# Combine phase: token layer norm moved to `bn_stats` on the vector engine, with the normalisation applied by the scalar engine

A Trainium2 kernel in raw Bass, reviewed for correctness before it was run.

## The reference

~~~python
import numpy as np
import jax
import jax.numpy as jnp
def _softmax(x, axis=-1):
    return jax.nn.softmax(x, axis=axis)
def _gelu(x):
    return jax.nn.gelu(x, approximate=True)
def _silu(x):
    return jax.nn.silu(x)
def _sigmoid(x):
    return jax.nn.sigmoid(x)
def _layernorm(x, axis=-1, eps=1e-5):
    m = jnp.mean(x, axis=axis, keepdims=True)
    v = jnp.var(x, axis=axis, keepdims=True)
    return (x - m) / jnp.sqrt(v + eps)
def _scatter_add(tgt, idx, src, axis=0):
    return tgt.at[idx].add(src)
def _segment_sum(src, seg, n):
    return jax.ops.segment_sum(src, seg, n)
kernel_name = 'mk_metaformer_d1_conv_nhwc128_9d13c5'
def setup_inputs(seed: int = 0):
    np.random.seed(seed)
    _w = jnp.asarray
    def _rec_inputs():
        import jax
        import jax.numpy as jnp
        _gk = jax.random.key(seed)
        x = -0.0003929 + 0.9999 * jax.random.normal(jax.random.fold_in(_gk, 1), (4, 256, 128, 128), jnp.float32)
        return x
    x = _rec_inputs()
    def _L0_conv_setup():
        import jax, jax.numpy as jnp
        import numpy as np
        C = 256
        NH = 16
        HD = C // NH
        H = 128
        W = 128
        N = 4
        D = float(np.sqrt(C))
        def _conv1x1(w, x):
            return jnp.einsum('oc,nchw->nohw', w, x)
        key = jax.random.key(seed)
        ks = jax.random.split(key, 12)
        u = lambda k, s: jax.random.uniform(k, s, jnp.float32, 0.1, 0.9)
        nrm = lambda k, s: jax.random.normal(k, s, jnp.float32) * 0.02
        return {'x': jax.random.normal(ks[0], (N, C, H, W), jnp.float32), 'wq': nrm(ks[1], (C, C)), 'wk': nrm(ks[2], (C, C)), 'wv': nrm(ks[3], (C, C)), 'wo': nrm(ks[4], (C, C)), 'rq': u(ks[5], (NH, HD, W, W)), 'rk': u(ks[6], (NH, HD, W, W)), 'rv': u(ks[7], (NH, HD, W, W)), 'Gq': u(ks[8], (NH, 1, 1, 1)), 'Gk': u(ks[9], (NH, 1, 1, 1)), 'Gv1': u(ks[10], (NH, 1, 1, 1)), 'Gv2': u(ks[11], (NH, 1, 1, 1))}
    _L0_conv_all = _L0_conv_setup()
    _L0_conv_in = {k: v for k, v in _L0_conv_all.items() if k in ('wq', 'wk', 'wv', 'wo', 'rq', 'rk', 'rv', 'Gq', 'Gk', 'Gv1', 'Gv2', )}
    del _L0_conv_all
    def _L0_ffn_setup():
        import jax, jax.numpy as jnp
        import numpy as np
        B, S, D, E, H, O, K = (512, 2048, 128, 64, 512, 128, 8)
        key = jax.random.key(seed)
        k0, k1, k2, k3 = jax.random.split(key, 4)
        x = jax.random.normal(k0, (B, S, D), dtype=jnp.float32)
        gate_w = jax.random.normal(k1, (E, D), dtype=jnp.float32) * (1.0 / np.sqrt(D))
        gate_b = jnp.zeros((E,), dtype=jnp.float32)
        weight1 = jax.random.uniform(k2, (E, D + 1, H), dtype=jnp.float32, minval=-1.0, maxval=1.0) * (1.0 / np.sqrt(D + 1))
        weight2 = jax.random.uniform(k3, (E, H + 1, O), dtype=jnp.float32, minval=-1.0, maxval=1.0) * (1.0 / np.sqrt(H + 1))
        return {'x': x, 'gate_w': gate_w, 'gate_b': gate_b, 'weight1': weight1, 'weight2': weight2}
    _L0_ffn_all = _L0_ffn_setup()
    _L0_ffn_in = {k: v for k, v in _L0_ffn_all.items() if k in ('gate_w', 'gate_b', 'weight1', 'weight2', )}
    del _L0_ffn_all
    return {
        "x": x,
        "L0_conv_wq": _L0_conv_in["wq"],
        "L0_conv_wk": _L0_conv_in["wk"],
        "L0_conv_wv": _L0_conv_in["wv"],
        "L0_conv_wo": _L0_conv_in["wo"],
        "L0_conv_rq": _L0_conv_in["rq"],
        "L0_conv_rk": _L0_conv_in["rk"],
        "L0_conv_rv": _L0_conv_in["rv"],
        "L0_conv_Gq": _L0_conv_in["Gq"],
        "L0_conv_Gk": _L0_conv_in["Gk"],
        "L0_conv_Gv1": _L0_conv_in["Gv1"],
        "L0_conv_Gv2": _L0_conv_in["Gv2"],
        "L0_ffn_gate_w": _L0_ffn_in["gate_w"],
        "L0_ffn_gate_b": _L0_ffn_in["gate_b"],
        "L0_ffn_weight1": _L0_ffn_in["weight1"],
        "L0_ffn_weight2": _L0_ffn_in["weight2"],
    }
def reference(x, L0_conv_wq, L0_conv_wk, L0_conv_wv, L0_conv_wo, L0_conv_rq, L0_conv_rk, L0_conv_rv, L0_conv_Gq, L0_conv_Gk, L0_conv_Gv1, L0_conv_Gv2, L0_ffn_gate_w, L0_ffn_gate_b, L0_ffn_weight1, L0_ffn_weight2):
    import jax
    import jax.numpy as jnp
    def _L0_conv_ref(x, wq, wk, wv, wo, rq, rk, rv, Gq, Gk, Gv1, Gv2):
        import jax, jax.numpy as jnp
        import numpy as np
        C = 256
        NH = 16
        HD = C // NH
        H = 128
        W = 128
        N = 4
        D = float(np.sqrt(C))
        def _conv1x1(w, x):
            return jnp.einsum('oc,nchw->nohw', w, x)
        n = x.shape[0]
        q = _conv1x1(wq, x).reshape(n, NH, HD, H, W)
        k = _conv1x1(wk, x).reshape(n, NH, HD, H, W)
        v = _conv1x1(wv, x).reshape(n, NH, HD, H, W)
        qk = jnp.einsum('nhcij,nhciw->nhijw', q, k) / D
        qrq = jnp.einsum('nhcij,chjw->nhijw', q, rq) / D
        krk = jnp.einsum('nhcij,chjw->nhijw', k, rk) / D
        weight = jax.nn.softmax(qk + Gq * qrq + Gk * krk, axis=3)
        out = jnp.einsum('nhijw,nhciw->nhcij', weight, Gv1 * v) + jnp.einsum('nhijw,chjw->nhcij', weight, Gv2 * rv)
        out = out.reshape(n, C, H, W)
        return _conv1x1(wo, out)
    def _L0_ffn_ref(x, gate_w, gate_b, weight1, weight2):
        import jax, jax.numpy as jnp
        import numpy as np
        B, S, D, E, H, O, K = (512, 2048, 128, 64, 512, 128, 8)
        Bn, Sn, Dn = x.shape
        logits = jnp.einsum('bsd,ed->bse', x, gate_w) + gate_b
        probs = jax.nn.softmax(logits, axis=1)
        vals, idx = jax.lax.top_k(probs.transpose(0, 2, 1), K)
        topv = vals.transpose(0, 2, 1)
        topi = idx.transpose(0, 2, 1)
        flat_idx = topi.reshape(Bn, K * E)
        gathered = jnp.take_along_axis(x, flat_idx[:, :, None], axis=1)
        gathered = gathered.reshape(Bn, K, E, Dn)
        pooled = jnp.einsum('bked,bke->bed', gathered, topv)
        ones = jnp.ones((E, Bn, 1), dtype=x.dtype)
        h = jnp.concatenate([pooled.transpose(1, 0, 2), ones], axis=-1)
        h = jax.nn.gelu(jnp.einsum('ebd,edh->ebh', h, weight1), approximate=False)
        h = jnp.concatenate([h, ones], axis=-1)
        out = jnp.einsum('ebh,eho->ebo', h, weight2)
        out = out.transpose(1, 0, 2)
        weighted = jnp.einsum('beo,bke->bkeo', out, topv).reshape(Bn, K * E, O)
        outputs = jnp.zeros((Bn, Sn, O), dtype=x.dtype)
        outputs = outputs.at[jnp.arange(Bn)[:, None], flat_idx].add(weighted)
        return outputs
    def _gn(v, G=32, eps=1e-5):
        B_, H_, W_, C_ = v.shape
        g = v.reshape(B_, H_, W_, G, C_ // G)
        m = jnp.mean(g, axis=(1, 2, 4), keepdims=True)
        s = jnp.var(g, axis=(1, 2, 4), keepdims=True)
        return ((g - m) / jnp.sqrt(s + eps)).reshape(v.shape)
    def _ln_c(v, eps=1e-6):
        m = jnp.mean(v, axis=-1, keepdims=True)
        s = jnp.var(v, axis=-1, keepdims=True)
        return (v - m) / jnp.sqrt(s + eps)
    def _ln_t(v, eps=1e-5):
        m = jnp.mean(v, axis=-1, keepdims=True)
        s = jnp.var(v, axis=-1, keepdims=True)
        return (v - m) / jnp.sqrt(s + eps)
    def _to_tokens(v):
        B_, H_, W_, C_ = v.shape
        return v.reshape(B_, H_ * W_, C_)
    def _from_tokens(t, like):
        return t.reshape(like.shape)
    x = x + _L0_conv_ref(_ln_c(x), L0_conv_wq, L0_conv_wk, L0_conv_wv, L0_conv_wo, L0_conv_rq, L0_conv_rk, L0_conv_rv, L0_conv_Gq, L0_conv_Gk, L0_conv_Gv1, L0_conv_Gv2)
    t = _to_tokens(x)
    t = t + _L0_ffn_ref(_ln_t(t), L0_ffn_gate_w, L0_ffn_gate_b, L0_ffn_weight1, L0_ffn_weight2)
    x = _from_tokens(t, x)
    return x
_drawn_inputs = setup_inputs
def setup_inputs(seed=0):
    import zlib
    import numpy as np
    out = dict(_drawn_inputs(seed))
    spreads = {'L0_ffn_gate_b': (0.0, 0.1)}
    factors = {'L0_conv_wq': 8.0,
     'L0_conv_wk': 8.0,
     'L0_conv_wv': 8.0,
     'L0_conv_rq': 8.0,
     'L0_conv_rk': 8.0,
     'L0_conv_rv': 8.0,
     'L0_conv_Gq': 8.0,
     'L0_conv_Gk': 8.0,
     'L0_conv_Gv1': 8.0,
     'L0_ffn_gate_w': 8.0,
     'L0_ffn_weight1': 8.0,
     'L0_ffn_weight2': 8.0}
    for name, (base, spread) in spreads.items():
        noise = np.random.default_rng([zlib.crc32(name.encode()), seed]).standard_normal(out[name].shape)
        drawn = base * np.exp(spread * noise) if base else spread * noise
        out[name] = jnp.asarray(drawn.astype(out[name].dtype))
    for name, factor in factors.items():
        out[name] = (out[name] * factor).astype(out[name].dtype)
    return out
~~~

## The kernel before

This version passed the check below.

Parts that the change does not touch are left out, as marked.

~~~python
from contextlib import ExitStack
import concourse.bass as bass
from concourse import mybir
P = 128
ALU = mybir.AluOpType
ACT = mybir.ActivationFunctionType
BF16 = mybir.dt.bfloat16
F32 = mybir.dt.float32
U32 = mybir.dt.uint32
AX_X = mybir.AxisListType.X
N, C, H, W = 4, 256, 128, 128
NH = 16
HD = C // NH
PIX = H * W
CHALF = C // P
EXPERTS, TOPK, HID = 64, 8, 512
CONV_EPS, TOKEN_EPS = 1e-6, 1e-5
ROOT = float(C) ** -0.25
BANK = 512
LARGEST = 3.4e38
class Scope:
    def __init__(self, nc, ctx, phase):
        self.nc, self.ctx, self.phase = nc, ctx, phase
    def sb(self, name, shape, dt=F32):
        return self.ctx.enter_context(self.nc.sbuf_tensor(f"{self.phase}_{name}", shape, dt))
    def ps(self, name, shape, dt=F32):
        return self.ctx.enter_context(self.nc.psum_tensor(f"{self.phase}_{name}", shape, dt))
    def sem(self, name):
        return self.ctx.enter_context(self.nc.semaphore(f"{self.phase}_{name}"))
# ... lines 30 to 34 left out
def prepare(nc, d):
    with ExitStack() as ctx:
# ... lines 37 to 87 left out
        def _(dve):
# ... lines 89 to 93 left out
            for a in range(CHALF):
                dve.tensor_scalar(w_in[:, 2, a], w_in[:, 2, a], gain_v[:, a:a + 1], None, ALU.mult).then_inc(w_scaled, 1)
            for m in range(2):
                dve.tensor_scalar(w_in[:, m], w_in[:, m], ROOT, None, ALU.mult).then_inc(w_scaled, 1)
            dve.tensor_scalar(gain_r[:, :], gain_r[:, :], ROOT, None, ALU.mult).then_inc(w_scaled, 1)
            for b in range(8):
                m, a = b // 2, b % 2
# ... lines 101 to 135 left out
ROWS = 8
CHUNK = ROWS * W
NCHUNK = N * PIX // CHUNK
GROUPS = CHALF * ROWS
G = 4
PAIR = 2
class LayerNorm:
    TICKS = 8
    def __init__(self, s, eps):
# ... lines 145 to 148 left out
        self.tick, self.squared, self.rooted = s.sem("ln_tick"), s.sem("ln_squared"), s.sem("ln_rooted")
    def mean_of(self, dve, x, k):
        tick, base = self.tick, self.TICKS * k
        dve.tensor_reduce(self.t[:, :], x, AX_X, ALU.add).then_inc(tick, 1)
        dve.wait_ge(tick, base + 1)
        dve.tensor_scalar(self.mean[:, :], self.t[:, :], -1.0 / W, None, ALU.mult).then_inc(tick, 1)
    def centre(self, dve, x, k):
        tick, base = self.tick, self.TICKS * k
        dve.wait_ge(tick, base + 2)
        return dve.tensor_tensor(self.xc[:, :, :], x, self.mean[:, :].unsqueeze(2).broadcast_to([P, GROUPS, W]), ALU.add)
    def square(self, act, centred, count):
        act.wait_ge(centred, count)
        act.activation(self.sq[:, :, :], self.xc[:, :, :], ACT.Square).then_inc(self.squared, 1)
    def variance(self, dve, k):
        tick, base = self.tick, self.TICKS * k
        dve.wait_ge(self.squared, k + 1)
        dve.tensor_reduce(self.t[:, :], self.sq[:, :, :], AX_X, ALU.add).then_inc(tick, 1)
        dve.wait_ge(tick, base + 3)
        dve.tensor_scalar(self.var[:, :], self.t[:, :], 1.0 / W, self.eps, ALU.mult, ALU.add).then_inc(tick, 1)
    def root(self, act, k):
        act.wait_ge(self.tick, self.TICKS * k + 4)
        act.activation(self.std[:, :], self.var[:, :], ACT.Sqrt).then_inc(self.rooted, 1)
    def scale(self, dve, out, k):
        tick, base = self.tick, self.TICKS * k
        dve.wait_ge(self.rooted, k + 1)
        dve.reciprocal(self.inv[:, :], self.std[:, :]).then_inc(tick, 1)
        dve.wait_ge(tick, base + 5)
        dve.tensor_tensor(self.t[:, :], self.inv[:, :], self.inv[:, :], ALU.mult).then_inc(tick, 1)
        dve.wait_ge(tick, base + 6)
        dve.scalar_tensor_tensor(out=self.t[:, :], in0=self.t[:, :], scalar=-0.5, in1=self.var[:, :], op0=ALU.mult, op1=ALU.mult).then_inc(tick, 1)
        dve.wait_ge(tick, base + 7)
        dve.scalar_tensor_tensor(out=self.inv[:, :], in0=self.t[:, :], scalar=1.5, in1=self.inv[:, :], op0=ALU.add, op1=ALU.mult).then_inc(tick, 1)
        dve.wait_ge(tick, base + 8)
        return dve.tensor_tensor(out, self.xc[:, :, :], self.inv[:, :].unsqueeze(2).broadcast_to([P, GROUPS, W]), ALU.mult)
# ... lines 183 to 190 left out
def project(nc, d):
    with ExitStack() as ctx:
        s = Scope(nc, ctx, "proj")
        TILES = 8
# ... lines 195 to 213 left out
        def _(sp):
# ... lines 215 to 219 left out
            with sp.Fori(0, N) as n:
                with sp.Fori(0, H // ROWS // 2) as i:
                    for u in range(2):
                        k = n * (H // ROWS) + i * 2 + u
                        sp.wait_ge(centred, k + 1)
                        for a in range(CHALF):
                            sp.dma_start(x[u][:, a * ROWS:(a + 1) * ROWS, :].rearrange("c i w -> c (i w)"),
                                         x_in[bass.ds(n, 1), :, a, bass.ds((i * 2 + u) * CHUNK, CHUNK)].rearrange("n c x -> (n c) x")).then_inc(x_loaded[u], 16)
        @block.vector
        def _(dve):
            dve.sem_inc(v_done, 8)
            def body(k, u, first, last):
                def normalise(m, v):
                    dve.wait_ge(x_loaded[v], 16 * m + 32 - 16 * v)
                    ln.mean_of(dve, x[v][:, :, :], m)
                    ln.centre(dve, x[v][:, :, :], m).then_inc(centred, 1)
                    ln.variance(dve, m)
                    dve.wait_ge(v_done, 4 * m + 4)
                    ln.scale(dve, xn[v][:, :, :].rearrange("c a (i w) -> c (a i) w", w=W), m).then_inc(xn_ready, 1)
                if first:
                    normalise(0, 0)
# ... lines 241 to 244 left out
        def _(act):
# ... lines 246 to 250 left out
            def body(k, u, first, last):
# ... lines 252 to 257 left out
                def store(m, v):
                    act.wait_ge(qk_read, TILES * m + TILES + 4)
                    act.dma_start(d["qk"][:, bass.ds(m * CHUNK, CHUNK)].rearrange("(t o) x -> o t x", t=4), qk_out[v][:, :, :]).then_inc(stored[v], 16)
                    act.wait_ge(v_read, 4 * m + 8)
                    act.dma_start(d["v_t"][:, :, bass.ds(m * ROWS, ROWS), :].rearrange("h w i c -> w h (i c)"),
                                  v_out[v][:, :, :, :].rearrange("w h i c -> w h (i c)")).then_inc(v_stored[v], 16)
                if first:
                    ln.square(act, centred, 3)
                    ln.root(act, 0)
                act.wait_ge(stored[u], 8 * k - 8 * u + 16)
                for j in range(TILES):
# ... lines 269 to 274 left out
                    if j == 2 and not last:
                        ln.square(act, centred, k + 4)
                    if j == 4:
                        value(0)
                        value(1)
                    if j == 5 and not last:
                        ln.root(act, k + 1)
                value(2)
                value(3)
# ... lines 284 to 311 left out
IU = 64
HU = H // IU
UPH = N * HU
UNITS = NH * UPH
BUFS = 4
JG = W // G
JB = BANK // IU
ROUNDS = 2 * JG // JB
PR = 8
PIECES = IU // PR
HR = PR // 2
HALVES = IU // HR
FILLS = IU // 16
HROWS = IU // 2
JT = JG // 2
STORES_G = JG // JT
STORES_R = W // JT
QUARTERS = JG // JB
TURN = 6 * BUFS
def attend(nc, d):
    with ExitStack() as ctx:
# ... lines 333 to 335 left out
        qk = [s.sb(f"qk{b}", [P, IU // PAIR, JG, PAIR]) for b in range(2)]
        own = [s.sb(f"own{b}", [P, 2, ROWS // PAIR, W, PAIR]) for b in range(2)]
        rv = s.sb("rv", [P, W, HD])
        vt = [s.sb(f"vt{a}", [P, HROWS, HD]) for a in range(2)]
# ... lines 340 to 351 left out
        rel_done, own_done, rel_read, begun, added = (s.sem(n) for n in ("rel_done", "own_done", "rel_read", "begun", "added"))
        exped, summed, inverted, normed = (s.sem(n) for n in ("exped", "summed", "inverted", "normed"))
        v_done, r_done, v_read, r_read = (s.sem(n) for n in ("v_done", "r_done", "v_read", "r_read"))
        cleared = s.sem("cleared")
# ... lines 356 to 358 left out
        def row_of(p, r):
            return HROWS * (p // (PIECES // 2)) + ROWS * (2 * (p % 2) + r // HR) + HR * (p % (PIECES // 2) // 2) + r % HR
        def piece(tile, p):
            first = row_of(p, 0) - row_of(p, 0) % (2 * ROWS)
            at = HR * (p % (PIECES // 2) // 2)
            if len(tile.shape) == 2:
                return tile[:, first:first + 2 * ROWS].rearrange("w (x r) -> w x r", x=2)[:, :, at:at + HR]
            return tile[:, first:first + 2 * ROWS, :].rearrange("w (x r) j -> w x r j", x=2)[:, :, at:at + HR, :]
        def later(eng, semaphore, value):
            if not (isinstance(value, int) and value <= 0):
# ... lines 369 to 578 left out
        def _(act):
# ... lines 580 to 587 left out
            def exp_half(u, v, p):
                act.wait_ge(added, HALVES * u + p + 1)
                for r in range(HR):
                    i = row_of(p // 2, p % 2 * HR + r)
                    last = act.activation(scores[v % BUFS][:, i, :], scores[v % BUFS][:, i, :], ACT.Exp, bias=negmax[v % BUFS][:, i:i + 1], scale=-1.0)
                last.then_inc(exped, 1)
            def read_r(u, b):
# ... lines 595 to 620 left out
        def _(dve):
            def sums_of(u, v, k):
                dve.wait_ge(exped, HALVES * u + 2 * k + 2)
                dve.tensor_reduce(piece(total[v], k), piece(scores[v], k), AX_X, ALU.add).then_inc(summed, 1)
                dve.wait_ge(summed, PIECES * u + k + 1)
                dve.reciprocal(piece(inverse[v], k), piece(total[v], k)).then_inc(inverted, 1)
            def read_v(u, b):
                dve.wait_ge(v_done, FILLS * u + b + 1)
# ... lines 629 to 631 left out
            def add_and_largest(u, v, p):
                dve.wait_ge(own_done, PIECES * u + p + 1)
                if p == 0:
                    dve.wait_ge(rel_read, ROUNDS * u + ROUNDS)
                dve.sem_inc(begun, 1)
                for r in range(PR):
                    i = row_of(p, r)
                    last = dve.tensor_tensor_reduce(out=scores[v][:, i, :], in0=ps[:, 2 * (p % 2) + r // HR, (r % HR) * W:(r % HR + 1) * W], in1=scores[v][:, i, :],
                                                    scale=-1.0, scalar=LARGEST, op0=ALU.add, op1=ALU.min, accum_out=negmax[v][:, i:i + 1])
                    if r % HR == HR - 1:
                        last.then_inc(added, 1)
            BEHIND = 2
# ... lines 644 to 662 left out
        def _(pool):
            def scale_relative(h, a):
                part = slice(a * JB, (a + 1) * JB)
                pool.wait_ge(rs_loaded[a], 128 * h + 128)
                pool.wait_ge(gain_loaded, 128 * h + 128)
                pool.tensor_tensor(rs[:, part, :], rs[:, part, :], gain[:, :].unsqueeze(2).broadcast_to([P, JB, W]), ALU.mult).then_inc(rs_ready[a], 1)
            def normalise(u, v, p):
                pool.wait_ge(inverted, PIECES * u + p + 1)
                pool.tensor_tensor(piece(scores[v], p), piece(scores[v], p), piece(inverse[v], p).unsqueeze(3).broadcast_to([P, 2, HR, W]),
                                   ALU.mult).then_inc(normed, 1)
            def head(h, last):
                for k in range(UPH):
                    for p in range(PIECES):
                        if k == UPH - 2 and not last and p % 2 == 1:
                            scale_relative(h + 1, p // 2)
                        normalise(UPH * h + k, k % BUFS, p)
            for a in range(QUARTERS):
                scale_relative(0, a)
            with pool.Fori(0, NH - 1) as h:
                head(h, False)
            head(NH - 1, True)
def combine(nc, d):
    with ExitStack() as ctx:
        s = Scope(nc, ctx, "comb")
        PER = H // ROWS
        sum_v = [s.sb(f"sum_v{u}", [P, CHALF, CHUNK]) for u in range(2)]
        sum_r = [s.sb(f"sum_r{u}", [P, CHALF, STORES_R, ROWS, JT]) for u in range(2)]
        x = [s.sb(f"x{u}", [P, CHALF, CHUNK]) for u in range(2)]
        att = [s.sb(f"att{u}", [P, CHALF, CHUNK]) for u in range(2)]
        x1 = [s.sb(f"x1{u}", [P, CHALF, CHUNK]) for u in range(2)]
        tn = [s.sb(f"tn{u}", [P, GROUPS, W]) for u in range(2)]
        tnt = s.sb("tnt", [P, 4, BANK])
        logits = s.sb("logits", [P, P, H])
        wo = s.sb("wo", [P, CHALF, C])
        gate = s.sb("gate", [EXPERTS, W])
        gate_t = s.sb("gate_t", [P, EXPERTS])
        gate_b = s.sb("gate_b", [P, 1])
        ident = s.sb("ident", [P, P])
        top = s.sb("top", [P, TOPK])
        top_at = s.sb("top_at", [P, TOPK], U32)
        neg = s.sb("neg", [P, 1])
        expsum = s.sb("expsum", [P, 1])
        y_ps = s.ps("y_ps", [P, 4, BANK])
        t_ps = s.ps("t_ps", [P, 2, BANK])
        l_ps = s.ps("l_ps", [P, 2, BANK])
        ln = LayerNorm(s, TOKEN_EPS)
        consts_loaded, ident_zero, ident_ready, gate_turned, gate_ready = (s.sem(n) for n in ("consts_loaded", "ident_zero", "ident_ready", "gate_turned", "gate_ready"))
        loaded = [s.sem(f"loaded{u}") for u in range(2)]
        att_ready, y_done, x1_ready, centred, tn_ready = (s.sem(n) for n in ("att_ready", "y_done", "x1_ready", "centred", "tn_ready"))
        turned, tnt_ready, l_done, l_ready = (s.sem(n) for n in ("turned", "tnt_ready", "l_done", "l_ready"))
        x1_stored = [s.sem(f"x1_stored{u}") for u in range(2)]
        cleared, topped, found, negated, summed, cand_stored = (s.sem(n) for n in ("cleared", "topped", "found", "negated", "summed", "cand_stored"))
        block = ctx.enter_context(nc.Block())
        x_in, x1_out = (d[n].rearrange("n (a c) i w -> n c a (i w)", a=CHALF) for n in ("x", "out"))
        DMAS = 2 + 2 + 2
        def images(eng, body, after=None):
            with eng.Fori(0, N) as n:
                body(n * PER, 0, 0)
                body(n * PER + 1, 1, 1)
                with eng.Fori(1, PER // 2 - 1) as i:
                    for u in range(2):
                        body(n * PER + 2 * i + u, u, 2)
                body(n * PER + PER - 2, 0, PER - 2)
                body(n * PER + PER - 1, 1, PER - 1)
                if after:
                    after(n)
        @block.sync
        def _(sp):
            sp.dma_start(wo[:, :, :], d["w_t"][3].rearrange("(a c) o -> c a o", a=CHALF)).then_inc(consts_loaded, 16)
            sp.dma_start(gate[:, :], d["gate_w"]).then_inc(consts_loaded, 16)
            for a in range(CHALF):
                sp.dma_start(gate_b[a * EXPERTS:(a + 1) * EXPERTS, :], d["gate_b"].rearrange("(e z) -> e z", z=1)).then_inc(consts_loaded, 16)
            with sp.Fori(0, N) as n:
                with sp.Fori(0, PER // 2) as i:
                    for u in range(2):
                        at = 2 * i + u
                        k = n * PER + at
                        sp.wait_ge(att_ready, 2 * k + 2)
                        for a in range(CHALF):
                            sp.dma_start(sum_v[u][:, a, :], d["att_v"].rearrange("n (a c) x -> n a c x", a=CHALF)[bass.ds(n, 1), a, :, bass.ds(at * CHUNK, CHUNK)]
                                         .rearrange("n c x -> (n c) x")).then_inc(loaded[u], 16)
                            sp.dma_start(sum_r[u][:, a].rearrange("c g i j -> c g (i j)"),
                                         d["att_r"].rearrange("n (a c) g i j -> n a c g (i j)", a=CHALF)[bass.ds(n, 1), a, :, :, bass.ds(at * ROWS * JT, ROWS * JT)]
                                         .rearrange("n c g x -> (n c) g x")).then_inc(loaded[u], 16)
                        sp.wait_ge(x1_ready, 4 * k + 4)
                        for a in range(CHALF):
                            sp.dma_start(x[u][:, a, :], x_in[bass.ds(n, 1), :, a, bass.ds(at * CHUNK, CHUNK)]
                                         .rearrange("n c x -> (n c) x")).then_inc(loaded[u], 16)
        @block.gpsimd
        def _(pool):
            make_identity(pool, ident, ident_zero, ident_ready)
            pool.sem_inc(att_ready, 4)
            with pool.Fori(0, N * PER // 2) as i:
                for u in range(2):
                    k = 2 * i + u
                    pool.wait_ge(loaded[u], i * 16 * DMAS + 16 * DMAS)
                    pool.wait_ge(y_done, 4 * k + 4)
                    for a in range(CHALF):
                        pool.tensor_tensor(att[u][:, a, :].rearrange("c (i g j) -> c i g j", i=ROWS, g=STORES_R),
                                           sum_v[u][:, a, :].rearrange("c (i g j) -> c i g j", i=ROWS, g=STORES_R),
                                           sum_r[u][:, a].rearrange("c g i j -> c i g j"), ALU.add).then_inc(att_ready, 1)
        @block.tensor
        def _(pe):
            pe.sem_inc(y_done, 8)
            pe.wait_ge(ident_ready, 1)
            pe.wait_ge(consts_loaded, 64)
            pe.transpose(t_ps[:, 0, 0:EXPERTS], gate[:, :], ident[0:EXPERTS, 0:EXPERTS]).then_inc(gate_turned, 1)
            pe.wait_ge(gate_ready, 1)
            def project_out(k, u):
                pe.wait_ge(att_ready, 2 * k + 6)
                for b in range(4):
                    sub, o = b // 2, b % 2
                    pe.wait_ge(x1_ready, 4 * k + b + 5)
                    for a in range(CHALF):
                        last = pe.matmul(y_ps[:, b], wo[:, a, o * P:(o + 1) * P], att[u][:, a, sub * BANK:(sub + 1) * BANK],
                                         start=a == 0, stop=a == CHALF - 1)
                    last.then_inc(y_done, 1)
            def body(k, u, place):
                if place == 0:
                    project_out(k, 0)
                    project_out(k + 1, 1)
                if place < PER - 2:
                    project_out(k + 2, u)
                pe.wait_ge(tn_ready, k + 1)
                for q in range(4):
                    pe.wait_ge(tnt_ready, 4 * k + q + 1)
                    a, rows = q // 2, range(4 * (q % 2), 4 * (q % 2) + 4)
                    for r, i in enumerate(rows):
                        last = pe.transpose(t_ps[:, q % 2, r * P:(r + 1) * P], tn[u][:, a * ROWS + i, :], ident[:, :])
                    last.then_inc(turned, 1)
                pe.wait_ge(tnt_ready, 4 * k + 6)
                for sub in range(2):
                    pe.wait_ge(l_ready, 2 * k + sub + 1)
                    for a in range(CHALF):
                        last = pe.matmul(l_ps[a * EXPERTS:(a + 1) * EXPERTS, sub], gate_t[:, :], tnt[:, 2 * a + sub, :], start=True, stop=True,
                                         tile_position=(0, a * EXPERTS))
                    last.then_inc(l_done, 1)
            images(pe, body)
        @block.vector
        def _(dve):
            dve.sem_inc(x1_ready, 8)
            dve.wait_ge(gate_turned, 1)
            dve.tensor_copy(gate_t[:, :], t_ps[:, 0, 0:EXPERTS]).then_inc(gate_ready, 1)
            def residual(k, u, half_k):
                for b in range(4):
                    sub, o = b // 2, b % 2
                    dve.wait_ge(y_done, 4 * k + b + 9)
                    if b == 0:
                        dve.wait_ge(loaded[u], 8 * DMAS * k - 8 * DMAS * u + 16 * DMAS)
                        dve.wait_ge(x1_stored[u], 16 * k - 16 * u + 32)
                    at = slice(sub * BANK, (sub + 1) * BANK)
                    dve.tensor_tensor(x1[u][:, o, at], y_ps[:, b], x[u][:, o, at], ALU.add).then_inc(x1_ready, 1)
            def body(k, u, place):
                if place == 0:
                    residual(k, 0, 0)
                dve.wait_ge(x1_ready, 4 * k + 12)
                rows = x1[u][:, :, :].rearrange("c a (i w) -> c (a i) w", w=W)
                ln.mean_of(dve, rows, k)
                ln.centre(dve, rows, k).then_inc(centred, 1)
                if place < PER - 1:
                    residual(k + 1, 1 - u, 0)
                ln.variance(dve, k)
                dve.wait_ge(turned, 4 * k + 4)
                ln.scale(dve, tn[u][:, :, :], k).then_inc(tn_ready, 1)
            def best(n):
                dve.wait_ge(l_ready, 2 * PER * n + 2 * PER + 2)
                dve.wait_ge(cand_stored, 48 * n + 48)
                dve.memset(neg[:, :], 0.0).then_inc(cleared, 1)
                every = logits[:, :, :].rearrange("p c i -> p (c i)")
                dve.max(top[:, :], every).then_inc(topped, 1)
                dve.wait_ge(cleared, n + 1)
                dve.wait_ge(topped, n + 1)
                dve.tensor_scalar(neg[:, :], top[:, 0:1], -1.0, None, ALU.mult).then_inc(negated, 1)
                dve.max_index(top_at[:, :], top[:, :], every).then_inc(found, 1)
            images(dve, body, best)
        @block.scalar
        def _(act):
            act.sem_inc(turned, 8)
            act.sem_inc(tnt_ready, 2)
            act.sem_inc(l_ready, 2)
            act.sem_inc(cand_stored, 48)
            for u in range(2):
                act.sem_inc(x1_stored[u], 32)
            act.wait_ge(consts_loaded, 64)
            def keep(k):
                for sub in range(2):
                    act.wait_ge(l_done, 2 * k + sub + 3)
                    row = (k % PER) * ROWS + 4 * sub
                    act.activation(logits[:, :, bass.ds(row, 4)].rearrange("p c i -> p i c"), l_ps[:, sub].rearrange("p (i c) -> p i c", i=4),
                                   ACT.Identity, bias=gate_b[:, :]).then_inc(l_ready, 1)
            def body(k, u, place):
                ln.square(act, centred, k + 1)
                if place:
                    keep(k - 1)
                ln.root(act, k)
                for a in range(CHALF):
                    act.dma_start(x1_out[bass.ds(k // PER, 1), :, a, bass.ds((k % PER) * CHUNK, CHUNK)].rearrange("n c x -> (n c) x"),
                                  x1[u][:, a, :]).then_inc(x1_stored[u], 16)
                for q in range(4):
                    act.wait_ge(turned, 4 * k + q + 9)
                    if q == 0:
                        act.wait_ge(l_done, 2 * k + 2)
                    act.activation(tnt[:, q], t_ps[:, q % 2], ACT.Copy).then_inc(tnt_ready, 1)
                if place == PER - 1:
                    keep(k)
            def exponentials(n):
                act.wait_ge(negated, n + 1)
                act.wait_ge(found, n + 1)
                every = logits[:, :, :].rearrange("p c i -> p (c i)")
                act.activation(every, every, ACT.Exp, bias=neg[:, :], accum_out=expsum[:, :]).then_inc(summed, 1)
                act.wait_ge(summed, n + 1)
                for name, tile in (("cand", top), ("cand_at", top_at), ("cand_sum", expsum)):
                    act.dma_start(d[name][bass.ds(n, 1)].rearrange("n p k -> (n p) k"), tile[:, :]).then_inc(cand_stored, 16)
            act.sem_inc(l_done, 2)
            images(act, body, exponentials)
            act.wait_ge(cand_stored, 48 * N + 48)
            for u in range(2):
                act.wait_ge(x1_stored[u], 32 * (N * PER // 2 + 1))
SLOTS = N * TOPK // 2
COLS = TOPK // 2
TOKENS = N * C * H
SKIP = 2 * TOKENS
def experts(nc, d):
    with ExitStack() as ctx:
        s = Scope(nc, ctx, "exp")
        GE = 8
        HC = HID // P
        cand = s.sb("cand", [EXPERTS, N, 2 * TOPK])
        cand_at = s.sb("cand_at", [EXPERTS, N, 2 * TOPK], U32)
        cand_sum = s.sb("cand_sum", [EXPERTS, N, 2])
        cand_tok = s.sb("cand_tok", [EXPERTS, N, 2 * TOPK])
        order = s.sb("order", [EXPERTS, 2 * TOPK])
        best = s.sb("best", [EXPERTS, N, TOPK])
        best_at = s.sb("best_at", [EXPERTS, N, TOPK], U32)
        best_pos = s.sb("best_pos", [EXPERTS, N, TOPK])
        same = s.sb("same", [EXPERTS, N, TOPK, 2 * TOPK])
        token = s.sb("token", [EXPERTS, N, TOPK])
        off = s.sb("off", [EXPERTS, N, 2 + TOPK])
        expo = s.sb("expo", [EXPERTS, N, 2 + TOPK])
        z = s.sb("z", [EXPERTS, N, 2])
        zsum, zinv = s.sb("zsum", [EXPERTS, N]), s.sb("zinv", [EXPERTS, N])
        prob = s.sb("prob", [EXPERTS, N, TOPK])
        weight = s.sb("weight", [P, SLOTS])
        index = s.sb("index", [P, SLOTS])
        index_u = s.sb("index_u", [P, SLOTS], U32)
        dup, index_w, index_wu = s.sb("dup", [P, SLOTS]), s.sb("index_w", [P, SLOTS]), s.sb("index_wu", [P, SLOTS], U32)
        rows = s.sb("rows", [P, SLOTS, W])
        tn = s.sb("tn", [P, SLOTS, W])
        weighted = s.sb("weighted", [P, SLOTS, W])
        result = s.sb("result", [P, SLOTS, W])
# ... lines 913 to 931 left out
        o_ps = [s.ps("o_ps", [P, BANK]), p_ps]
        ln = LayerNorm(s, TOKEN_EPS)
        names = ("loaded", "tick", "ident_zero", "ident_ready", "consts", "offs", "expd", "indexed", "gathered", "centred", "scaled", "pooled_done", "pooled_ready",
                 "bias_turned", "bias_ready", "spread_ready", "index_turned", "index_copied", "group_ready", "hid_done", "hid_biased",
                 "hid_ready", "out_done", "out_ready", "out_turned", "weighted_ready", "equal_ready", "summed", "result_ready", "scattered")
# ... lines 937 to 941 left out
        def _(sp):
# ... lines 943 to 949 left out
            sp.dma_start(b2[:, :], d["weight2"][:, HID, :]).then_inc(m["loaded"], 16)
            sp.sem_inc(m["out_done"], 2)
            with sp.Fori(0, EXPERTS // GE // 2) as i:
                for u in range(2):
# ... lines 954 to 957 left out
        def _(pool):
# ... lines 959 to 971 left out
            for c in range(SLOTS):
                pool.indirect_dma_start(out=rows[:, c, :], out_offset=None, in_=table,
                                        in_offset=bass.IndirectOffsetOnAxis(ap=index_u[:, c:c + 1], axis=0)).then_inc(m["gathered"], 16)
            for n in range(N):
# ... lines 976 to 981 left out
        def _(dve):
# ... lines 983 to 996 left out
            for n in range(N):
                for a in range(2):
                    at = slice(a * TOPK, (a + 1) * TOPK)
                    done(dve.tensor_scalar(cand_tok[:, n, at], cand_tok[:, n, at], float((n * CHALF + a) * P * H), None, ALU.add))
            done(dve.tensor_copy(best_pos[:, :, :], best_at[:, :, :]))
            for n in range(N):
                shape = [EXPERTS, TOPK, 2 * TOPK]
                done(dve.tensor_tensor(same[:, n], best_pos[:, n, :].unsqueeze(2).broadcast_to(shape), order[:, :].unsqueeze(1).broadcast_to(shape), ALU.is_equal))
                done(dve.tensor_tensor(same[:, n], same[:, n], cand_tok[:, n, :].unsqueeze(1).broadcast_to(shape), ALU.mult))
            done(dve.tensor_reduce(token[:, :, :], same[:, :, :, :], AX_X, ALU.add))
            for k in range(2):
                done(dve.tensor_copy(index[k * EXPERTS:(k + 1) * EXPERTS, :], token[:, :, k::2].rearrange("e n q -> e (n q)")))
            dve.tensor_copy(index_u[:, :], index[:, :]).then_inc(m["indexed"], 1)
            dve.tensor_copy(spread[:, :, :], index[:, :].unsqueeze(2).broadcast_to([P, SLOTS, P])).then_inc(m["spread_ready"], 1)
            dve.wait_ge(m["expd"], 1)
            done(dve.tensor_tensor(z[:, :, :], expo[:, :, 0:2], cand_sum[:, :, :], ALU.mult))
            done(dve.tensor_reduce(zsum[:, :], z[:, :, :], AX_X, ALU.add))
            done(dve.reciprocal(zinv[:, :], zsum[:, :]))
            done(dve.tensor_tensor(prob[:, :, :], expo[:, :, 2:], zinv[:, :].unsqueeze(2).broadcast_to([EXPERTS, N, TOPK]), ALU.mult))
            for k in range(2):
                done(dve.tensor_copy(weight[k * EXPERTS:(k + 1) * EXPERTS, :], prob[:, :, k::2].rearrange("e n q -> e (n q)")))
# ... lines 1018 to 1021 left out
            dve.wait_ge(m["gathered"], 16 * SLOTS)
            ln.mean_of(dve, rows[:, :, :], 0)
            ln.centre(dve, rows[:, :, :], 0).then_inc(m["centred"], 1)
            ln.variance(dve, 0)
            done(ln.scale(dve, tn[:, :, :], 0))
            dve.tensor_tensor(tn[:, :, :], tn[:, :, :], weight[:, :].unsqueeze(2).broadcast_to([P, SLOTS, W]), ALU.mult).then_inc(m["scaled"], 1)
            dve.wait_ge(m["pooled_done"], 1)
            done(dve.tensor_copy(pooled[:, :, :].rearrange("x e n -> x n e"), p_ps[:, 0:N * EXPERTS].rearrange("x (n e) -> x n e", n=N)))
            dve.wait_ge(m["bias_ready"], 1)
            def give(g, u):
                dve.wait_ge(m["hid_done"], g + 1)
                dve.tensor_copy(pooled_g[u][:, :, :], pooled[:, bass.ds(g * GE, GE), :]).then_inc(m["group_ready"], 1)
            def bias(g, u):
                dve.wait_ge(m["hid_done"], g + 3)
                dve.tensor_tensor(hid_in[u][:, :, :], h_ps[u][:, 0:GE * HC * N].rearrange("p (c n) -> p c n", n=N),
                                  b1_t[:, bass.ds(g * GE, GE), :].rearrange("p e c -> p (e c)").unsqueeze(2).broadcast_to([P, GE * HC, N]), ALU.add).then_inc(m["hid_biased"], 1)
            def finish(g, u):
                dve.wait_ge(m["out_done"], g + 3)
                for k in range(2):
                    last = dve.tensor_tensor(out_t[:, :, k, bass.ds(g * GE, GE)].rearrange("o n e -> o e n"), o_ps[u][:, 0:GE * N].rearrange("o (e n) -> o e n", n=N),
                                             b2_t[:, bass.ds(g * GE, GE)].unsqueeze(2).broadcast_to([P, GE, N]), ALU.add)
                last.then_inc(m["out_ready"], 1)
            for c in range(SLOTS // 4):
# ... lines 1045 to 1048 left out
            for n in range(N):
# ... lines 1050 to 1053 left out
                done(last)
                done(dve.tensor_tensor(first_only[:, :, :], equal[:, n * COLS:(n + 1) * COLS, :], earlier[:, :, :], ALU.mult))
                done(dve.tensor_reduce(dup[:, n * COLS:(n + 1) * COLS], first_only[:, :, :], AX_X, ALU.add))
            done(dve.tensor_scalar(dup[:, :], dup[:, :], 0.0, float(SKIP), ALU.is_gt, ALU.mult))
            done(dve.tensor_tensor(index_w[:, :], index[:, :], dup[:, :], ALU.add))
            done(dve.tensor_copy(index_wu[:, :], index_w[:, :]))
            GROUPS_E = EXPERTS // GE
            give(0, 0)
            give(1, 1)
            with dve.Fori(0, GROUPS_E // 2 - 1) as i:
                for u in range(2):
                    bias(2 * i + u, u)
                    give(2 * i + u + 2, u)
                    finish(2 * i + u, u)
            for u in range(2):
                bias(GROUPS_E - 2 + u, u)
                finish(GROUPS_E - 2 + u, u)
            for n in range(N):
                dve.wait_ge(m["out_turned"], n + 1)
                dve.tensor_tensor(weighted[:, n * COLS:(n + 1) * COLS, :], a_ps[:, n, 0:P].unsqueeze(1).broadcast_to([P, COLS, W]),
                                  weight[:, n * COLS:(n + 1) * COLS].unsqueeze(2).broadcast_to([P, COLS, W]), ALU.mult).then_inc(m["weighted_ready"], 1)
            for n in range(N):
                dve.wait_ge(m["summed"], n + 1)
                dve.tensor_tensor(result[:, n * COLS:(n + 1) * COLS, :], a_ps[:, n, :].rearrange("p (c x) -> p c x", c=COLS), rows[:, n * COLS:(n + 1) * COLS, :],
                                  ALU.add).then_inc(m["result_ready"], 1)
        @block.scalar
        def _(act):
            act.wait_ge(m["offs"], 3)
            act.activation(expo[:, :, :], off[:, :, :], ACT.Exp).then_inc(m["expd"], 1)
            ln.square(act, m["centred"], 1)
            ln.root(act, 0)
            with act.Fori(0, EXPERTS // GE // 2) as i:
                for u in range(2):
# ... lines 1087 to 1089 left out
        def _(pe):
            pe.sem_inc(m["hid_done"], 2)
            pe.wait_ge(m["ident_ready"], 1)
            pe.wait_ge(m["loaded"], 16 * 8)
# ... lines 1094 to 1104 left out
            for n in range(N):
                for q in range(COLS):
                    last = pe.matmul(p_ps[:, n * EXPERTS:(n + 1) * EXPERTS], tn[:, n * COLS + q, :], fold[:, :], start=q == 0, stop=q == COLS - 1)
            last.then_inc(m["pooled_done"], 1)
            def hidden(g, u):
# ... lines 1110 to 1138 left out
PHASES = (prepare, project, attend, combine, experts)
def build(nc, d, phases=PHASES):
    def scratch(name, shape, dt=F32):
        d[name] = nc.dram_tensor(name, shape, dt, kind="Internal").ap()
# ... lines 1143 to 1154 left out
_INS = ["x", "L0_conv_wq", "L0_conv_wk", "L0_conv_wv", "L0_conv_wo", "L0_conv_rq", "L0_conv_rk", "L0_conv_rv",
        "L0_conv_Gq", "L0_conv_Gk", "L0_conv_Gv1", "L0_conv_Gv2",
        "L0_ffn_gate_w", "L0_ffn_gate_b", "L0_ffn_weight1", "L0_ffn_weight2"]
def kernel(**inputs):
# ... lines 1159 to 1164 left out
    for name in _INS:
# ... lines 1166 to 1168 left out
        d[short] = nc.dram_tensor(f"in_{name}_dram", a.shape, _mybir.dt.from_np(a.dtype), kind="ExternalInput").ap()
    d["out"] = nc.dram_tensor("out_0_dram", (N, C, H, W), F32, kind="ExternalOutput").ap()
# ... lines 1171 to 1174 left out
~~~

## The change

The combine phase drops the shared `LayerNorm` helper, which centred, reduced and scaled whole tiles on the vector engine. Each `bn_stats` call now takes two image rows interleaved, so the even and odd halves of its six outputs are the statistics of one row each. The reciprocal root and one Newton step run on small [P, 16] tiles. The scalar engine then writes `tn` as `inv * x1 + shift`, one row per activation, straight from `x1`, which removes the full-size centred and squared tiles and relieves the vector engine.

~~~diff
--- before.py
+++ after.py
@@ -704,12 +704,15 @@
         expsum = s.sb("expsum", [P, 1])
         y_ps = s.ps("y_ps", [P, 4, BANK])
         t_ps = s.ps("t_ps", [P, 2, BANK])
         l_ps = s.ps("l_ps", [P, 2, BANK])
-        ln = LayerNorm(s, TOKEN_EPS)
+        stats = s.sb("stats", [P, GROUPS // 2, 2, 3])
+        var, std, inv, square, shift = (s.sb(n, [P, GROUPS]) for n in ("var", "std", "inv", "square", "shift"))
         consts_loaded, ident_zero, ident_ready, gate_turned, gate_ready = (s.sem(n) for n in ("consts_loaded", "ident_zero", "ident_ready", "gate_turned", "gate_ready"))
         loaded = [s.sem(f"loaded{u}") for u in range(2)]
-        att_ready, y_done, x1_ready, centred, tn_ready = (s.sem(n) for n in ("att_ready", "y_done", "x1_ready", "centred", "tn_ready"))
+        att_ready, y_done, x1_ready, tn_ready = (s.sem(n) for n in ("att_ready", "y_done", "x1_ready", "tn_ready"))
+        measured, var_ready, rooted, inverted, squared, corrected, refined, shifted = (
+            s.sem(n) for n in ("measured", "var_ready", "rooted", "inverted", "squared", "corrected", "refined", "shifted"))
         turned, tnt_ready, l_done, l_ready = (s.sem(n) for n in ("turned", "tnt_ready", "l_done", "l_ready"))
         x1_stored = [s.sem(f"x1_stored{u}") for u in range(2)]
         cleared, topped, found, negated, summed, cand_stored = (s.sem(n) for n in ("cleared", "topped", "found", "negated", "summed", "cand_stored"))
         block = ctx.enter_context(nc.Block())
@@ -782,9 +785,9 @@
                     project_out(k, 0)
                     project_out(k + 1, 1)
                 if place < PER - 2:
                     project_out(k + 2, u)
-                pe.wait_ge(tn_ready, k + 1)
+                pe.wait_ge(tn_ready, k + 3)
                 for q in range(4):
                     pe.wait_ge(tnt_ready, 4 * k + q + 1)
                     a, rows = q // 2, range(4 * (q % 2), 4 * (q % 2) + 4)
                     for r, i in enumerate(rows):
@@ -809,22 +812,36 @@
                     dve.wait_ge(y_done, 4 * k + b + 9)
                     if b == 0:
                         dve.wait_ge(loaded[u], 8 * DMAS * k - 8 * DMAS * u + 16 * DMAS)
                         dve.wait_ge(x1_stored[u], 16 * k - 16 * u + 32)
+                        dve.wait_ge(tn_ready, k + 1)
                     at = slice(sub * BANK, (sub + 1) * BANK)
                     dve.tensor_tensor(x1[u][:, o, at], y_ps[:, b], x[u][:, o, at], ALU.add).then_inc(x1_ready, 1)
             def body(k, u, place):
                 if place == 0:
                     residual(k, 0, 0)
                 dve.wait_ge(x1_ready, 4 * k + 12)
-                rows = x1[u][:, :, :].rearrange("c a (i w) -> c (a i) w", w=W)
-                ln.mean_of(dve, rows, k)
-                ln.centre(dve, rows, k).then_inc(centred, 1)
+                rows = x1[u][:, :, :].rearrange("c a (b r w) -> c (a b) w r", r=2, w=W)
+                for g in range(GROUPS // 2):
+                    last = dve.bn_stats(stats[:, g].rearrange("c r m -> c (r m)"), rows[:, g])
+                last.then_inc(measured, 1)
+                dve.wait_ge(measured, k + 1)
+                dve.tensor_scalar(var[:, :].rearrange("c (g r) -> c g r", r=2), stats[:, :, :, 2], 1.0 / W, TOKEN_EPS, ALU.mult, ALU.add).then_inc(var_ready, 1)
                 if place < PER - 1:
                     residual(k + 1, 1 - u, 0)
-                ln.variance(dve, k)
-                dve.wait_ge(turned, 4 * k + 4)
-                ln.scale(dve, tn[u][:, :, :], k).then_inc(tn_ready, 1)
+                dve.wait_ge(rooted, k + 1)
+                dve.wait_ge(tn_ready, k + 2)
+                dve.reciprocal(inv[:, :], std[:, :]).then_inc(inverted, 1)
+                dve.wait_ge(inverted, k + 1)
+                dve.tensor_tensor(square[:, :], inv[:, :], inv[:, :], ALU.mult).then_inc(squared, 1)
+                dve.wait_ge(squared, k + 1)
+                dve.scalar_tensor_tensor(out=square[:, :], in0=square[:, :], scalar=-0.5, in1=var[:, :], op0=ALU.mult, op1=ALU.mult).then_inc(corrected, 1)
+                dve.wait_ge(corrected, k + 1)
+                dve.scalar_tensor_tensor(out=inv[:, :], in0=square[:, :], scalar=1.5, in1=inv[:, :], op0=ALU.add, op1=ALU.mult).then_inc(refined, 1)
+                dve.wait_ge(refined, k + 1)
+                dve.scalar_tensor_tensor(out=shift[:, :].rearrange("c (g r) -> c g r", r=2), in0=stats[:, :, :, 1], scalar=-1.0,
+                                         in1=inv[:, :].rearrange("c (g r) -> c g r", r=2), op0=ALU.mult, op1=ALU.mult).then_inc(shifted, 1)
+                dve.wait_ge(shifted, k + 1)
             def best(n):
                 dve.wait_ge(l_ready, 2 * PER * n + 2 * PER + 2)
                 dve.wait_ge(cand_stored, 48 * n + 48)
                 dve.memset(neg[:, :], 0.0).then_inc(cleared, 1)
@@ -838,8 +855,9 @@
         @block.scalar
         def _(act):
             act.sem_inc(turned, 8)
             act.sem_inc(tnt_ready, 2)
+            act.sem_inc(tn_ready, 2)
             act.sem_inc(l_ready, 2)
             act.sem_inc(cand_stored, 48)
             for u in range(2):
                 act.sem_inc(x1_stored[u], 32)
@@ -850,15 +868,21 @@
                     row = (k % PER) * ROWS + 4 * sub
                     act.activation(logits[:, :, bass.ds(row, 4)].rearrange("p c i -> p i c"), l_ps[:, sub].rearrange("p (i c) -> p i c", i=4),
                                    ACT.Identity, bias=gate_b[:, :]).then_inc(l_ready, 1)
             def body(k, u, place):
-                ln.square(act, centred, k + 1)
                 if place:
                     keep(k - 1)
-                ln.root(act, k)
+                act.wait_ge(var_ready, k + 1)
+                act.activation(std[:, :], var[:, :], ACT.Sqrt).then_inc(rooted, 1)
                 for a in range(CHALF):
                     act.dma_start(x1_out[bass.ds(k // PER, 1), :, a, bass.ds((k % PER) * CHUNK, CHUNK)].rearrange("n c x -> (n c) x"),
                                   x1[u][:, a, :]).then_inc(x1_stored[u], 16)
+                act.wait_ge(shifted, k + 1)
+                act.wait_ge(turned, 4 * k + 4)
+                for r in range(GROUPS):
+                    last = act.activation(tn[u][:, r, :], x1[u][:, r // ROWS, (r % ROWS) * W:(r % ROWS + 1) * W], ACT.Identity,
+                                          bias=shift[:, r:r + 1], scale=inv[:, r:r + 1])
+                last.then_inc(tn_ready, 1)
                 for q in range(4):
                     act.wait_ge(turned, 4 * k + q + 9)
                     if q == 0:
                         act.wait_ge(l_done, 2 * k + 2)
~~~

## The check

The check is the build for the chip, then a run in the instruction-level simulator with its race detector on. The run must end, and the outputs must be finite and agree with the reference within bounds. The ways it can end:

A. it passes
B. a data race: two accesses to the same memory (SBUF, PSUM or DRAM) that nothing orders, a PSUM bank conflict among them
C. a semaphore race: a wait that different increments can meet, or an increment or clear that is not ordered with a wait and can change what the wait sees
D. deadlock or hang: instructions wait on each other for ever, whether the build finds the cycle, the simulator stops, or the run times out
E. NaN or inf turns up in an output or on the way
F. wrong values: finite, but they differ from the reference by more than the check allows
G. a read of memory that was never written or still holds another tile's data, or an access out of bounds
H. the build refuses the kernel: no space, an operand or instruction that the hardware rules do not allow, or a check of the builder such as low-precision accumulation
I. the chip stops the program with an error

## The review, before the run

**`tn_ready` counts.** ACT adds 2 at the start, then 1 after the sixteenth row of each trip, so trips 0..j give j+3.
- PE waits `k + 3`, which is trip k.
- `residual(k)` waits `k + 1`, which is trip k-2, the last ACT reader of the same `x1[u]`.
- DVE waits `k + 2` before `reciprocal`, which is trip k-1, the last ACT reader of `inv` and `shift`.

All three are exact. At k=0 the values 1 and 2 are met by the preload.

**`tn[u]` reuse.** The wait on `turned` at `4 * k + 4` moved from DVE to ACT along with the writer. With 8 preloaded and 4 per trip, trip k-2 ends at 4k+4. Nothing else depended on DVE holding that wait.

**`x1[u]`.**
- `bn_stats` follows `x1_ready` at `4 * k + 12`, which is 8+4(k+1).
- The output DMA follows `var_ready`, itself behind that wait.
- The ACT rows follow `shifted`.
- Overwriting waits for both `x1_stored` and `tn_ready`.

**Small tiles.** The Trainium skill's VectorE page says the per-op drain does not make a same-engine read-after-write safe, so each link needs a wait.
- `stats`: `measured` before the reads. The next `bn_stats` comes after `shifted`, and the `var` read is covered through `rooted`.
- `var`: ACT reads after `var_ready`. DVE reads it after `rooted`. The next write is behind both.
- `std`: ACT rewrites it only after having waited for `shifted` of the previous trip, which is after the `reciprocal`.
- `square`, `inv`, `shift`: the chain `inverted`, `squared`, `corrected`, `refined`, `shifted` has one increment per trip and waits at k+1.

Increments sit only on the last of 8 `bn_stats` or 16 activations. In-order completion covers the rest, and `exp_half` and `add_and_largest` already use this form.

**Deadlock.**
- ACT trip k waits for `shifted`, which sits after `residual(k+1)` on DVE.
- That residual needs `project_out(k+1)`, which PE issues in trip k-1 before its `tn_ready` wait, or at the start of trip k when `place == 0`.
- It also needs the DMA and the `tn` rows of ACT trip k-1. Neither needs ACT trip k.
- `keep(k-1)` needs PE trip k-1, fed by the copies ACT has already issued.
- At an image end, `best` needs all `keep` calls. The last one needs only the PE trip already fed. `residual(k+1)` is skipped there, and the next image opens with `residual(k, 0, 0)`.

No cycle appears.

**Semaphore races.** New semaphores each have one incrementing engine. For `turned`, PE can add only after ACT's `tnt_ready` preload, which follows the preload of `turned`.

**Layout.** `"c a (b r w) -> c (a b) w r"` gives 8 groups. The merge of a and b is legal since 4*256 = 1024. Each group is [P, 128, 2] with the row index innermost, so even elements are row 2g and odd elements row 2g+1. The flat index (g r) is a*8+2b+r, matching `r // ROWS` and `r % ROWS` on ACT.

**Numerics.** Slot 2 is taken as count times variance, so `1.0 / W` with 128 elements per parity gives the variance. The Newton step is inv*(1.5 - 0.5*var*inv²), and `shift` is -mean*inv. The ScalarE page gives activation as func(scale*in+bias) with per-partition pointers, so the affine is right. Rows have small means, so no harmful cancellation is expected.

**Space and bounds.** `LayerNorm`'s full-size tiles leave and a few small ones arrive. PSUM allocation is unchanged. All 16 columns of `var`, `std`, `inv` and `shift` are written before being read.

**Least trusted place.** `dve.bn_stats(stats[:, g].rearrange(...), rows[:, g])` passes a two-dimensional free pattern and relies on the six-value order and the even/odd split over the flattened pattern. The shown code cannot confirm that the builder accepts this. The 256 elements and the flattened [P, 6] output look deliberate and consistent.

A 82%, B 4%, C 2%, D 3%, E 1%, F 3%, G 1%, H 4%, I 0%.

Forecast: A

## The result

The version passed the check.

## An earlier try

An earlier version of this change failed with a data race:

~~~text
RaceCondition: Single-core race (core 0)
WRITE(comb_stats) without proper synchronization with prior op READ(comb_stats) which is DVE instruction #19879, but this WRITE is only synchronized with DVE instructions through #19878.
Prior Instruction I-29771 : DVE TensorScalarPtr wait:S[comb_refined]>=R[DVE_tmp_29703] out=[dt.float32@comb_shift_set:[[16, 128], [1, 16]]] in=[dt.float32@comb_stats_set+1:[[48, 128], [3, 16]], -1, dt.float32@comb_inv_set:[[16, 128], [1, 16]]] op0=AluOpType.mult reverse0=False op1=AluOpType.mult reverse1=False apply_transpose=False is_tensor_scalar_addr=False is_scalar_tensor_tensor=True is_tensor_tensor_scan=False negate_second_output=False  update:S[comb_shifted]++1
Current Instruction I-29773 : DVE BNStats wait:S[comb_x1_ready]>=R[DVE_tmp_29757] out=[dt.float32@comb_stats_set:[[48, 128], [1, 6]]] in=[dt.float32@comb_x11_set:[[2048, 128], [1, 128], [128, 2]]] 
~~~

From that version to this one:

~~~diff
--- before.py
+++ after.py
@@ -834,18 +834,19 @@
                 dve.wait_ge(inverted, k + 1)
                 dve.tensor_tensor(square[:, :], inv[:, :], inv[:, :], ALU.mult).then_inc(squared, 1)
                 dve.wait_ge(squared, k + 1)
                 dve.scalar_tensor_tensor(out=square[:, :], in0=square[:, :], scalar=-0.5, in1=var[:, :], op0=ALU.mult, op1=ALU.mult).then_inc(corrected, 1)
                 dve.wait_ge(corrected, k + 1)
                 dve.scalar_tensor_tensor(out=inv[:, :], in0=square[:, :], scalar=1.5, in1=inv[:, :], op0=ALU.add, op1=ALU.mult).then_inc(refined, 1)
                 dve.wait_ge(refined, k + 1)
                 dve.scalar_tensor_tensor(out=shift[:, :].rearrange("c (g r) -> c g r", r=2), in0=stats[:, :, :, 1], scalar=-1.0,
                                          in1=inv[:, :].rearrange("c (g r) -> c g r", r=2), op0=ALU.mult, op1=ALU.mult).then_inc(shifted, 1)
+                dve.wait_ge(shifted, k + 1)
             def best(n):
                 dve.wait_ge(l_ready, 2 * PER * n + 2 * PER + 2)
                 dve.wait_ge(cand_stored, 48 * n + 48)
                 dve.memset(neg[:, :], 0.0).then_inc(cleared, 1)
                 every = logits[:, :, :].rearrange("p c i -> p (c i)")
                 dve.max(top[:, :], every).then_inc(topped, 1)
                 dve.wait_ge(cleared, n + 1)
                 dve.wait_ge(topped, n + 1)
                 dve.tensor_scalar(neg[:, :], top[:, 0:1], -1.0, None, ALU.mult).then_inc(negated, 1)
~~~

## Why

The version holds because the accesses to each small tile are ordered by the phase's own waits, in place of those inside `LayerNorm`. One of those waits is proved necessary by a run.

**`stats`, DVE against itself.** The last reader in a trip is the `scalar_tensor_tensor` that takes `stats[:, :, :, 1]` and increments `shifted`. The next writer inside an image is the first `bn_stats` of the next `body`.
- Between them the earlier try had only `dve.wait_ge(x1_ready, 4 * k + 12)`.
- That count is met by `residual`, which DVE ran in the trip before, ahead of the read. It therefore orders nothing after the read.
- The last wait that covered DVE's own work was `refined`, one instruction short. The tool said so: "only synchronized with DVE instructions through #19878", while the reader was #19879.
- ACT's own `act.wait_ge(shifted, k + 1)` does not help, since no wait on DVE before that `bn_stats` depends on it.
- The added `dve.wait_ge(shifted, k + 1)` at the end of `body` closes the gap.
- At an image boundary `best` waits for `l_ready`. That count follows the last `keep`, PE's trip and ACT's wait on `shifted`, so that path was already ordered by count (not run apart).

**`x1[u]`, ACT against DVE.** ACT now reads `x1` to write `tn`. The DMA that feeds `x1_stored` is issued before those reads, so its completion does not cover them. Inside an image, PE's `project_out` for the overwriting trip comes before PE's `tn_ready` wait for the reading trip, so `y_done` does not cover them either.
- The order comes from the new `dve.wait_ge(tn_ready, k + 1)` in `residual`.
- With 2 preloaded and 1 per trip, that count means trip k-2 is finished, which is the last user of the same half.
- Without this line an overwrite inside an image would be unordered with ACT's rows (not run).

**`tn`, ACT to PE.** The preload of 2 shifts PE's wait to `k + 3`, which is trip k. Left at `k + 1`, it would be met at k=0 by the preload, and PE could transpose `tn[0]` before it was written (not run). In the other direction, ACT's last copy of trip k-1 already waited for `turned` at 4k+8. The wait at `4 * k + 4` is therefore met by program order.

**`inv` and `shift`, ACT against DVE.** DVE rewrites them only after `rooted` at k+1 and `tn_ready` at k+2. Both come from ACT after its rows of trip k-1.

**No cycle.** DVE's `residual(k + 1)` stands before the `shifted` increment of trip k, and ACT's rows of trip k stand after it. That residual needs PE's projection from trip k-1 (or from trip k at `place == 0`, ahead of PE's `tn_ready` wait) and ACT's rows of trip k-1. None of these needs ACT's trip k.

**Numbers.** The tool's operand `[[2048, 128], [1, 128], [128, 2]]` shows `bn_stats` walking column by column with the two rows innermost, so even and odd elements are separate rows. `comb_stats_set+1` with `[3, 16]` reads the sixteen means in the row order that ACT uses. Had the pattern been `r w` instead of `w r`, each triple would have mixed pixels of both rows (not run). The pass supports slot 2 as count times variance, scaled by `1.0 / W`.

The evidence does not settle how close the values come to the bounds, nor which of the other new waits could be dropped.

## On a chip

The pass leaves open whether `bn_stats` on a chip gives the same six-value order and even/odd split over the interleaved pattern; nothing shown states this. It also leaves open the chip's `Sqrt` error, which the ScalarE page reports as at most 58 ULP measured on [1,2); the code's Newton step refines the reciprocal that is built on it.

## The review in hindsight

The forecast was right. The step that decided it was the check of the small tiles one by one, above all "The next `bn_stats` comes after `shifted`". That is exactly the order whose absence stopped the earlier try.

The `tn_ready` arithmetic was also right and complete. It counted the preload of 2 against the three waits `k + 1`, `k + 2` and `k + 3`, and named the trip each one stands for. The `x1[u]` bullet rightly listed `tn_ready` beside `x1_stored`, as ACT's rows come after the DMA is issued.

The place it trusted least, the two-dimensional input of `bn_stats`, was a fair choice. The earlier try's message shows that the builder accepted that operand, and the pass shows that, in the simulator, the split gives the right rows. No real flaw stands out.

## What to carry to other kernels

When a helper with its own semaphore chain is replaced by open-coded steps, check the wrap from the last read of a small tile in one trip to its first write in the next, on the same engine too. A wait at the top of the next trip counts only if the increment that completes its count comes after that read; here `x1_ready` was met by older work, and the race detector refused it. When a new engine starts to read a shared buffer, find the wait that holds back the next writer, and recount every wait on a semaphore that has gained a preload.
